# A change to a kernel

A Trainium2 kernel in raw Bass. Each change is traced through the code before it is run; then its result is given, and at the end why.

## The inputs

From the reference program:

~~~python
kernel_name = 'mk_xattn_seq_d2_seqx_r4_e37ab4'
~~~

The reference program's inputs, by name, type and shape:

~~~text
x: float32 [32, 128, 512]
ctx_2048: float32 [32, 128, 512]
mask_Bx1xSxS2_ff0: float32 [32, 1, 128, 128]
L0_xattn_w_qk: float32 [128, 128]
L0_xattn_w_v: float32 [128, 128]
L0_xattn_b_v: float32 [128]
L0_xattn_w_t: float32 [128, 128]
L0_xattn_b_t: float32 [128]
L1_xattn_Wq: float32 [512, 512]
L1_xattn_bq: float32 [512]
L1_xattn_Wk: float32 [512, 128]
L1_xattn_bk: float32 [128]
L1_xattn_Wv: float32 [512, 128]
L1_xattn_bv: float32 [128]
L1_xattn_Wo: float32 [512, 512]
L1_xattn_bo: float32 [512]
L1_xattn_gamma: float32 [512]
L1_xattn_beta: float32 [512]
~~~

## The kernel

This version passes the check below. Parts that the changes do not touch are left out, as marked.

~~~python
from contextlib import ExitStack
import numpy as np
import concourse.bass as bass
from concourse import mybir
F32 = mybir.dt.float32
F32R = mybir.dt.float32r
I32 = mybir.dt.int32
ALU = mybir.AluOpType
ACT = mybir.ActivationFunctionType
AX = mybir.AxisListType
P = 128
B = 32
PAIRS = B // 2
N = 512
KC = N // P
KV = 8
G = 4
HD = 16
SCALE = 0.25
COL_EPS = 1e-7
LN_EPS = 1e-6
ONE = P
A0 = P + 2
X0 = A0 + P
CW = X0 + P
BW = P + 2
MROWS = 2 * G * 2
C_ID = 0
C_KVMASK = C_ID + P
C_ONES = C_KVMASK + KV
C_GMASK = C_ONES + 2 * 2 * HD
C_SEL = C_GMASK + G
C_ODD = C_SEL + KV
C_MODD = C_ODD + 2
C_LN = C_MODD + 2
LN_CONSTANTS = (1.0 / N, LN_EPS, 0.25, -0.5, 1.5)
C_ALL = C_LN + len(LN_CONSTANTS)
GEN_USES = (
# ... lines 39 to 43 left out
WIDE_USES = (
# ... lines 45 to 51 left out
    + [("en12", 1), ("en13", 1)] + [(f"st1{kv}", 2) for kv in range(4, KV)]
    + [(f"b{j}{h}", 1) for j in range(2) for h in range(2)]
)
GEN_SLOTS, WIDE_SLOTS = 2, 4
def ring(uses, slots, stages, stages_before):
    now = [n for n, s in uses if s in stages]
    before = [n for n, s in uses if s in stages_before]
    assert len(now) % slots == 0 and len(before) % slots == 0
    plan = {}
    for at, name in enumerate(now):
        if at >= slots:
            plan[name] = (at % slots, now[at - slots], 0)
        elif before:
            plan[name] = (at % slots, before[len(before) - slots + at], 1)
        else:
            plan[name] = (at % slots, None, 0)
    return plan
def build_xattn(nc, x, ctx, mask, w_qk, w_v, w_t, b_t, Wq, Wk, Wv, Wo, bo, gamma, beta, columns, consts, out):
    es = ExitStack()
    with es:
        def sb(name, shape, dt=F32):
            return es.enter_context(nc.sbuf_tensor(name, shape, dt))
        def ps(name, shape):
            return es.enter_context(nc.psum_tensor(name, shape, F32))
        cst = sb("cst", [P, C_ALL])
        ident = cst[:, C_ID:C_ID + P]
        kvmask = cst[:, C_KVMASK:C_KVMASK + KV]
        ones_eo = cst[:, C_ONES:C_ONES + 4 * HD].rearrange("p (o c) -> p o c", o=2)
        gmask = cst[0:64, C_GMASK:C_GMASK + G]
        parity = cst[:, C_ODD:C_ODD + 2]
        row_parity = cst[96:96 + MROWS, C_MODD:C_MODD + 2]
        sel_f = cst[0:64, C_SEL:C_SEL + KV]
        per_n, ln_eps, quarter, minus_half, three_halves = (
            cst[:, c:c + 1].broadcast_to([P, 2]) for c in range(C_LN, C_ALL))
        sel = sb("sel", [2 * G * KV, KV], F32R)
        ident_r = sb("ident_r", [P, P], F32R)
        cols = sb("cols", [P, G + 3])
        bq_raw, bk_s, bv_s, b0_s = cols[:, 0:G], cols[:, G:G + 1], cols[:, G + 1:G + 2], cols[:, G + 2:G + 3]
        gram_h = sb("gram_h", [P, P], F32R)
        gram_l = sb("gram_l", [P, P], F32R)
        cw_h = sb("cw_h", [P, CW], F32R)
        cw_l = sb("cw_l", [P, CW], F32R)
        cb_s = sb("cb_s", [P, CW])
        att = sb("att", [P, 2, KC, N])
        setup = att[:].rearrange("p a b n -> p (a b n)")
        cw_s = setup[:, 4 * N:4 * N + CW]
        wqk_s, wv_s, wt_s, wtT_s = (setup[:, 5 * N + n * P:5 * N + (n + 1) * P] for n in range(4))
        late = sb("late", [P, 2, 2, N])
        stage_w = late[:].rearrange("p a b n -> p (a b) n")
        wq_h = sb("wq_h", [P, KC, G, P], F32R)
        wq_l = sb("wq_l", [P, KC, G, P], F32R)
        wkv_h = sb("wkv_h", [P, 2, KC, P], F32R)
        wkv_l = sb("wkv_l", [P, 2, KC, P], F32R)
        wo_h = sb("wo_h", [P, G, N], F32R)
        wo_l = sb("wo_l", [P, G, N], F32R)
        bq_s = sb("bq_s", [P, G])
        bo_b = sb("bo_b", [P, N])
        gamma_b = sb("gamma_b", [P, N])
        beta_b = sb("beta_b", [P, N])
        mask_sums = sb("mask_sums", [P, 2])
        flag_col = sb("flag_col", [P, 2])
        flag_i = sb("flag_i", [1, 1], I32)
        xs = sb("xs", [P, 2, N])
        ys = sb("ys", [P, 2, N])
        mk = sb("mk", [P, 2, P])
        xh = sb("xh", [P, 2, N], F32R)
        xl = sb("xl", [P, 2, N], F32R)
        yh = sb("yh", [P, 2, N], F32R)
        yl = sb("yl", [P, 2, N], F32R)
        zh = sb("zh", [P, 2, N], F32R)
        zl = sb("zl", [P, 2, N], F32R)
        ta = sb("ta", [P, 2, KC, CW])
        negmax = sb("negmax", [P, 2, KC])
        rowsum = sb("rowsum", [P, 2, KC])
        rowinv = sb("rowinv", [P, 2, KC])
        colneg = sb("colneg", [P, 2, KC])
        colinv = sb("colinv", [P, 2, KC])
        x2 = sb("x2", [P, KC, 2, P])
        x2h = sb("x2h", [P, KC, 2, P], F32R)
        x2l = sb("x2l", [P, KC, 2, P], F32R)
        eth, etl = x2h, x2l
        kh = sb("kh", [P, 2, P], F32R)
        kl = sb("kl", [P, 2, P], F32R)
        kbh = sb("kbh", [P, 2, KV, P], F32R)
        kpl = sb("kpl", [P, 2, 2, P], F32R)
        qstack = sb("qstack", [P, KV // 2, 2, G, P], F32R)
        kstack = sb("kstack", [P, 2, KV, P], F32R)
        vts = sb("vts", [P, 2, P])
        v2 = sb("v2", [P, 2, KV, 2 * HD])
        qh = sb("qh", [P, 2, G, P], F32R)
        ql = sb("ql", [P, 2, G, P], F32R)
        maxima = sb("maxima", [P, 2, G * KV])
        mrow = sb("mrow", [P, 2, KV // 2, 2, 2 * G], F32R)
        mrep = sb("mrep", [2 * G * KV, G, P], F32R)
        prob = sb("prob", [P, KV, G * P])
        stage_o = prob[:, 0:G]
        stage_kv = x2[:].rearrange("p a j l -> p (a j l)").rearrange("p (w k c) -> p w k c", w=2, k=KC)
        all_masks = prob[:].rearrange("p k n -> p (k n)")
        res, outb = late[:, 0], late[:, 1]
        at = sb("at", [P, N])
        ath = sb("ath", [P, G, P], F32R)
        atl = sb("atl", [P, G, P], F32R)
        bns = sb("bns", [P, 2, 6])
        mv = sb("mv", [P, 2, 2])
        nv = sb("nv", [P, 8, 2])
        yi = sb("yi", [P, 2], I32)
        wide = ps("wide", [P, WIDE_SLOTS, N])
        gen = ps("gen", [P, GEN_SLOTS, N])
        den = ps("den", [P, N])
        outt = ps("outt", [P, N])
        SEMS = dict(
            xh_done=2, x_split=2, yh_done=2, y_split=2, kb_done=2, kp_done=1, ta_done=4, tv_done=2, xrb_done=2, gam_done=2, out_ready=2, ln_var=6, ln_step=13,
            z_ps=2, tva_ps=8, et_ps=2, k_ps=1, v_ps=1, vt_ps=2, en_ps=8, b_ps=4,
            q_ps=4, r_ps=2, mx_ps=16, m_ps=2, st_ps=16, den_ps=2, o_ps=2, wo_ps=2,
            zh_done=2, exp_done=8, ta_raw=8, eth_done=2, kh_done=1, vts_done=1, v2_done=4, x2h_done=2,
            qh_done=4, xr_done=2, prob_done=16, ath_done=2, nrm_done=2,
            zl_done=2, negmax_done=8, rowinv_done=2, colneg_done=2, colinv_done=2, pre_done=8,
            x2_done=2, x2l_done=2, etl_done=2, kl_done=1, ql_done=4, max_done=16, mrow_done=4, mrep_done=2, dinv_done=2,
            at_done=2, atl_done=2, res_done=2, bns_done=2, ln_sums=1, ln_guess=1,
        )
        sem = {k: es.enter_context(nc.semaphore(k)) for k in SEMS}
        x_in = es.enter_context(nc.semaphore("x_in"))
        y_in = es.enter_context(nc.semaphore("y_in"))
        mask_in = es.enter_context(nc.semaphore("mask_in"))
        qstack_in = [es.enter_context(nc.semaphore(f"qstack_in{p}")) for p in range(KV // 2)]
        kstack_in = es.enter_context(nc.semaphore("kstack_in"))
        out_sem = [es.enter_context(nc.semaphore(f"out_done{j}")) for j in range(2)]
        cst_in = es.enter_context(nc.semaphore("constants_in"))
        wqk_in = es.enter_context(nc.semaphore("wqk_in"))
        w0_in = es.enter_context(nc.semaphore("layer0_weights_in"))
        wkv_in = es.enter_context(nc.semaphore("wkv_in"))
        wq_in = es.enter_context(nc.semaphore("wq_in"))
        wo_in = es.enter_context(nc.semaphore("wo_in"))
        rows_in = es.enter_context(nc.semaphore("rows_in"))
        allmask_in = es.enter_context(nc.semaphore("allmask_in"))
        setup_pe = es.enter_context(nc.semaphore("setup_pe"))
        setup_dve = es.enter_context(nc.semaphore("setup_dve"))
        cw_ready = es.enter_context(nc.semaphore("cw_ready"))
        wkv_high = es.enter_context(nc.semaphore("wkv_high"))
        wkv_ready = es.enter_context(nc.semaphore("wkv_ready"))
        wq_high = es.enter_context(nc.semaphore("wq_high"))
        wq_ready = es.enter_context(nc.semaphore("wq_ready"))
        wo_high = es.enter_context(nc.semaphore("wo_high"))
        wo_ready = es.enter_context(nc.semaphore("wo_ready"))
        mask_sums_done = es.enter_context(nc.semaphore("mask_sums_done"))
        flag_marks = es.enter_context(nc.semaphore("flag_marks"))
        flag_ps = es.enter_context(nc.semaphore("flag_ps"))
        last_rows = es.enter_context(nc.semaphore("last_rows"))
        flag_ready = es.enter_context(nc.semaphore("flag_ready"))
        zeros_ready = es.enter_context(nc.semaphore("zeros_ready"))
        def wait(eng, name, pair, n):
            value = pair * SEMS[name] + (n + 1)
            if isinstance(value, int) and value <= 0:
                return
            eng.wait_ge(sem[name], value)
        RELEASE = {}
# ... lines 208 to 226 left out
        def plans(stages, before):
            return {**ring(GEN_USES, GEN_SLOTS, stages, before), **ring(WIDE_USES, WIDE_SLOTS, stages, before)}
        def slot(plan, name):
            return plan[name][0]
        def wait_slot(eng, plan, name, i):
            _, prev, back = plan[name]
            if prev is not None:
                signal, n, stage = RELEASE[prev]
                wait(eng, signal, i - back + 1 - stage, n)
        START = plans((0,), ())
        FIRST = plans((0, 1), (0,))
        SECOND = plans((0, 1, 2), (0, 1))
        FULL = plans((0, 1, 2), (0, 1, 2))
        NEXT_TO_LAST = plans((1, 2), (0, 1, 2))
        LAST = plans((2,), (1, 2))
        block = es.enter_context(nc.Block())
        @block.sync
        def _(sp):
            def load_x(pair):
                sp.dma_start(xs[:], x[bass.ts(pair, 2)].rearrange("b c n -> c b n")).then_inc(x_in, 16)
            def load_y(pair):
                sp.dma_start(ys[:], ctx[bass.ts(pair, 2)].rearrange("b c n -> c b n")).then_inc(y_in, 16)
            def load_mask(pair):
                sp.dma_start(mk[:], mask[bass.ts(pair, 2)].rearrange("b o l s -> l (b o) s")).then_inc(mask_in, 16)
            def store(pair, j):
                sp.dma_start(out[bass.ds(pair * 2 + j, 1)].rearrange("b l h -> l b h"),
                             outb[:, j:j + 1, :]).then_inc(out_sem[j], 16)
            def stack_q(q):
                wait(sp, "ql_done", q, G - 1)
                wait(sp, "st_ps", q - 1, 15)
                for p in range(KV // 2):
                    for part, src in enumerate((qh, ql, qh)):
                        sp.dma_start(qstack[32 * part:32 * part + 32, p].bitcast(F32),
                                     src[32 * p:32 * p + 32].bitcast(F32)).then_inc(qstack_in[p], 16)
            def stack_maxima(q):
                wait(sp, "mrep_done", q, 1)
                for p in range(KV // 2):
                    sp.dma_start(qstack[96:96 + MROWS, p, 1].bitcast(F32),
                                 mrep[MROWS * p:MROWS * (p + 1)].bitcast(F32)).then_inc(qstack_in[p], 16)
            def stack_k(i):
                wait(sp, "kb_done", i, 1)
                wait(sp, "kp_done", i, 0)
                wait(sp, "st_ps", i - 1, 15)
                for p in range(KV // 2):
                    rows, heads = slice(32 * p, 32 * p + 32), slice(2 * p, 2 * p + 2)
                    for part, src in enumerate((kbh[rows, :, heads], kbh[rows, :, heads], kpl[rows])):
                        sp.dma_start(kstack[32 * part:32 * part + 32, :, heads].bitcast(F32),
                                     src.bitcast(F32)).then_inc(kstack_in, 16)
            def iteration(i, load_next, s1, s2, s3, setup=False):
                if load_next:
                    wait(sp, "x_split", i, 1)
                    load_x(i + 1)
                if setup:
                    sp.dma_start(stage_w, Wq.rearrange("(k p) n -> p k n", p=P)).then_inc(wq_in, 16)
                    for dst, src in ((bo_b, bo), (gamma_b, gamma), (beta_b, beta)):
                        sp.dma_start(dst[:], src.partition_broadcast(P)).then_inc(rows_in, 16)
                    sp.wait_ge(mask_sums_done, 1)
                    sp.dma_start(stage_o, Wo.rearrange("(g p) n -> p g n", g=G)).then_inc(wo_in, 16)
                if s2:
                    stack_q(i - 1)
                    stack_maxima(i - 1)
                if s3:
                    for j in range(2):
                        if j == 1 and isinstance(i, int) and i == PAIRS + 1:
                            sp.wait_ge(last_rows, 3)
                        else:
                            wait(sp, "out_ready", i - 2, j)
                        store(i - 2, j)
                if s1:
                    if not isinstance(i, int) or i > 0:
                        sp.wait_ge(mask_in, i * 16)
                    wait(sp, "st_ps", i - 1, 15)
                    load_mask(i)
                if load_next:
                    wait(sp, "y_split", i, 1)
                    wait(sp, "et_ps", i, 1)
                    load_y(i + 1)
                if s1:
                    stack_k(i)
            sp.dma_start(wqk_s, w_qk).then_inc(wqk_in, 16)
            load_x(0)
            sp.dma_start(cst[:], consts).then_inc(cst_in, 16)
            for dst, src in ((wt_s, w_t), (wv_s, w_v), (cols[:], columns),
                             (cb_s[:, A0:A0 + P], b_t.partition_broadcast(P))):
                sp.dma_start(dst, src).then_inc(w0_in, 16)
            load_y(0)
            sp.dma_start(stage_kv[:, 0], Wk.rearrange("(k p) n -> p k n", p=P)).then_inc(wkv_in, 16)
            sp.dma_start(stage_kv[:, 1], Wv.rearrange("(k p) n -> p k n", p=P)).then_inc(wkv_in, 16)
            sp.dma_start(all_masks, mask.rearrange("b o l s -> (b o l s)").rearrange("(p f) -> p f", p=P)
                         ).then_inc(allmask_in, 16)
            iteration(0, True, True, False, False, setup=True)
            iteration(1, True, True, True, False)
            iteration(2, True, True, True, True)
            with sp.Fori(3, PAIRS - 1) as i:
                iteration(i, True, True, True, True)
            iteration(PAIRS - 1, False, True, True, True)
            iteration(PAIRS, False, False, True, True)
            iteration(PAIRS + 1, False, False, False, True)
            for j in range(2):
                sp.wait_ge(out_sem[j], 16 * PAIRS)
        @block.gpsimd
        def _(pool):
            one_col = ones_eo[:, 0, 0:1].broadcast_to([P, N])
            nc.gpsimd.memset(v2[:], 0.0).then_inc(zeros_ready, 1)
            def split_x(i, j):
                if j == 0:
                    pool.wait_ge(x_in, i * 16 + 16)
                wait(pool, "tva_ps", i - 1, 4 * j + 3)
                nc.gpsimd.tensor_tensor(xh[:, j], xs[:, j], one_col, ALU.mult).then_inc(sem["xh_done"], 1)
                wait(pool, "xh_done", i, j)
                nc.gpsimd.tensor_tensor(xl[:, j], xs[:, j], xh[:, j].bitcast(F32), ALU.subtract
                                        ).then_inc(sem["x_split"], 1)
            def split_y(i, j):
                if j == 0:
                    pool.wait_ge(y_in, i * 16 + 16)
                wait(pool, "en_ps", i - 1, 4 * j + 3)
                nc.gpsimd.tensor_tensor(yh[:, j], ys[:, j], one_col, ALU.mult).then_inc(sem["yh_done"], 1)
                wait(pool, "yh_done", i, j)
                nc.gpsimd.tensor_tensor(yl[:, j], ys[:, j], yh[:, j].bitcast(F32), ALU.subtract
                                        ).then_inc(sem["y_split"], 1)
            def spread_k(i):
                wait(pool, "kl_done", i, 0)
                wait(pool, "st_ps", i - 1, 15)
                for j in range(2):
                    shape = [P, KV, P]
                    nc.gpsimd.tensor_tensor(kbh[:, j], kh[:, j].bitcast(F32).unsqueeze(1).broadcast_to(shape),
                                            kvmask.unsqueeze(2).broadcast_to(shape), ALU.mult
                                            ).then_inc(sem["kb_done"], 1)
                shape = [P, 2, 2, P]
                nc.gpsimd.tensor_tensor(kpl[:], kl[:].bitcast(F32).unsqueeze(2).broadcast_to(shape),
                                        parity.unsqueeze(1).unsqueeze(3).broadcast_to(shape), ALU.mult
                                        ).then_inc(sem["kp_done"], 1)
            def add_bias(i, j, h):
                wait(pool, "ta_raw", i, 4 * j + 2 * h + 1)
                part = ta[:, j, 2 * h:2 * h + 2]
                nc.gpsimd.tensor_tensor(part, part, cb_s[:].unsqueeze(1).broadcast_to([P, 2, CW]), ALU.add
                                        ).then_inc(sem["ta_done"], 1)
            def scale_values(i, j):
                wait(pool, "rowinv_done", i, j)
                wait(pool, "ta_done", i, 2 * j + 1)
                part = ta[:, j, :, 0:BW]
                nc.gpsimd.tensor_tensor(part, part, rowinv[:, j].unsqueeze(2).broadcast_to([P, KC, BW]), ALU.mult
                                        ).then_inc(sem["tv_done"], 1)
            def residual_bias(q, j):
                wait(pool, "xr_done", q, j)
                nc.gpsimd.tensor_tensor(res[:, j], res[:, j], bo_b[:], ALU.add).then_inc(sem["xrb_done"], 1)
            def scale_shift(q, j):
                wait(pool, "nrm_done", q, j)
                nc.gpsimd.tensor_tensor(outb[:, j], outb[:, j], gamma_b[:], ALU.mult).then_inc(sem["gam_done"], 1)
                wait(pool, "gam_done", q, j)
                nc.gpsimd.tensor_tensor(outb[:, j], outb[:, j], beta_b[:], ALU.add).then_inc(sem["out_ready"], 1)
            def variance(q):
                step = [0]
                def link(ins):
                    ins.then_inc(sem["ln_var"], 1)
                    wait(pool, "ln_var", q, step[0])
                    step[0] += 1
                op = nc.gpsimd.tensor_tensor
                v, t, dev = nv[:, 0], nv[:, 4], nv[:, 5]
                wait(pool, "bns_done", q, 1)
                wait(pool, "nrm_done", q - 1, 1)
                op(mv[:], bns[:, :, 1:3], bns[:, :, 4:6], ALU.add)
                link(op(dev, bns[:, :, 1], bns[:, :, 4], ALU.subtract))
# ... lines 390 to 396 left out
            def newton_root(q):
                step = [0]
                def link(ins):
                    ins.then_inc(sem["ln_step"], 1)
                    wait(pool, "ln_step", q, step[0])
                    step[0] += 1
                op = nc.gpsimd.tensor_tensor
                half, t, dev, shift = nv[:, 1], nv[:, 4], nv[:, 5], nv[:, 7]
                wait(pool, "ln_guess", q, 0)
                for old, new in ((yi[:].bitcast(F32), nv[:, 2]), (nv[:, 2], nv[:, 3]), (nv[:, 3], nv[:, 6])):
                    link(op(t, old, old, ALU.mult))
# ... lines 408 to 411 left out
            def iteration(i, s1, s2, s3, split_next):
                if s3:
                    variance(i - 2)
                if split_next:
                    split_x(i + 1, 0)
                if s3:
                    newton_root(i - 2)
                if s1:
                    for j in range(2):
                        add_bias(i, j, 0)
                        add_bias(i, j, 1)
                if split_next:
                    split_x(i + 1, 1)
                if s2:
                    residual_bias(i - 1, 0)
                    residual_bias(i - 1, 1)
                if s3:
                    scale_shift(i - 2, 0)
                if s1:
                    scale_values(i, 0)
                if s3 and (s1 or s2):
                    scale_shift(i - 2, 1)
                if s1:
                    scale_values(i, 1)
                    spread_k(i)
                if split_next:
                    split_y(i + 1, 0)
                    split_y(i + 1, 1)
            pool.wait_ge(cst_in, 16)
            for j in range(2):
                split_x(0, j)
            for j in range(2):
                split_y(0, j)
            iteration(0, True, False, False, True)
            pool.wait_ge(wo_high, 1)
            nc.gpsimd.tensor_tensor(wo_l[:], stage_o, wo_h[:].bitcast(F32), ALU.subtract).then_inc(wo_ready, 1)
            pool.wait_ge(rows_in, 16 * 3)
            iteration(1, True, True, False, True)
            iteration(2, True, True, True, True)
            with pool.Fori(3, PAIRS - 1) as i:
                iteration(i, True, True, True, True)
            iteration(PAIRS - 1, True, True, True, False)
# ... lines 454 to 456 left out
        def _(pe):
            mm = nc.tensor.matmul
            pe.wait_ge(wqk_in, 16)
            mm(gen[:, 0, 0:P], wqk_s, wqk_s, start=True, stop=True)
            pe.wait_ge(w0_in, 16 * 4)
            pe.wait_ge(cst_in, 16)
            nc.tensor.transpose(den[:, 0:P], wt_s, ident).then_inc(setup_pe, 1)
            pe.wait_ge(setup_dve, 2)
            mm(wide[:, 0, 0:P], wv_s, wtT_s, start=True, stop=True)
            mm(outt[:, 0:P], b0_s.broadcast_to([P, P]), wtT_s, start=True, stop=True).then_inc(setup_pe, 1)
            pe.wait_ge(setup_dve, 3)
            def z_project(i, plan, j):
                wait(pe, "x_split", i + 1, j)
                wait_slot(pe, plan, f"z{j}", i)
                o = gen[:, slot(plan, f"z{j}")]
                mm(o, gram_h[:], xh[:, j], start=True, stop=False)
                mm(o, gram_h[:], xl[:, j], start=False, stop=False)
                mm(o, gram_l[:], xh[:, j], start=False, stop=True).then_inc(sem["z_ps"], 1)
            def tva_project(i, plan, j, k):
                name = f"tva{j}{k}"
                wait_slot(pe, plan, name, i)
                o = wide[:, slot(plan, name)]
                a, b = xh[:, j, bass.ts(k, P)], xl[:, j, bass.ts(k, P)]
                mm(o[:, 0:CW], a, cw_h[:], start=True, stop=False)
                mm(o[:, 0:CW], b, cw_h[:], start=False, stop=False)
                mm(o[:, 0:X0], a, cw_l[:, 0:X0], start=False, stop=True).then_inc(sem["tva_ps"], 1)
            def energy(i, plan, j, n):
                name = f"en{j}{n}"
                if n == 0:
                    wait(pe, "zl_done", i, j)
                    wait(pe, "y_split", i, j)
                wait_slot(pe, plan, name, i)
                o = wide[:, slot(plan, name)]
                a, b = yh[:, j, bass.ts(n, P)], yl[:, j, bass.ts(n, P)]
                mm(o, a, zh[:, j], start=True, stop=False)
                mm(o, a, zl[:, j], start=False, stop=False)
                mm(o, b, zh[:, j], start=False, stop=True).then_inc(sem["en_ps"], 1)
            def attend(i, plan, j, h):
                name = f"b{j}{h}"
                if h == 0:
                    wait(pe, "tv_done", i, j)
                wait_slot(pe, plan, name, i)
                for half in range(2):
                    m = 2 * h + half
                    o = wide[:, slot(plan, name), half * 256:half * 256 + BW]
                    for n in range(KC):
                        last = mm(o, att[:, j, n, bass.ts(m, P)], ta[:, j, n, 0:BW], start=n == 0, stop=n == KC - 1)
                last.then_inc(sem["b_ps"], 1)
            def ctx_transpose(i, plan, j):
                name = f"et{j}"
                if j == 0:
                    pe.wait_ge(y_in, i * 16 + 16)
                wait_slot(pe, plan, name, i)
                for k in range(KC):
                    last = nc.tensor.transpose(gen[:, slot(plan, name), bass.ts(k, P)], ys[:, j, bass.ts(k, P)], ident)
                last.then_inc(sem["et_ps"], 1)
            def kv_project(i, plan, name, n, done):
                wait(pe, "etl_done", i, 1)
                wait_slot(pe, plan, name, i)
                o = gen[:, slot(plan, name), 0:2 * P]
                for k in range(KC):
                    mm(o, wkv_h[:, n, k], eth[:, k], start=k == 0, stop=False)
                    mm(o, wkv_h[:, n, k], etl[:, k], start=False, stop=False)
                    last = mm(o, wkv_l[:, n, k], eth[:, k], start=False, stop=k == KC - 1)
                last.then_inc(sem[done], 1)
            def v_transpose(i, plan, j):
                name = f"vt{j}"
                wait(pe, "vts_done", i, 0)
                wait_slot(pe, plan, name, i)
                nc.tensor.transpose(gen[:, slot(plan, name), 0:P], vts[:, j], ident).then_inc(sem["vt_ps"], 1)
            def q_project(q, plan, i, g):
                name = f"q{g}"
                if g == 0:
                    wait(pe, "x2l_done", q, 1)
                wait_slot(pe, plan, name, i)
                o = gen[:, slot(plan, name), 0:2 * P]
                for k in range(KC):
                    mm(o, wq_h[:, k, g], x2h[:, k], start=k == 0, stop=False)
                    mm(o, wq_h[:, k, g], x2l[:, k], start=False, stop=False)
                    last = mm(o, wq_l[:, k, g], x2h[:, k], start=False, stop=k == KC - 1)
                last.then_inc(sem["q_ps"], 1)
            def residual_transpose(q, plan, i, j):
                name = f"r{j}"
                wait(pe, "x2_done", q, j)
                wait_slot(pe, plan, name, i)
                for k in range(KC):
                    last = nc.tensor.transpose(gen[:, slot(plan, name), bass.ts(k, P)], x2[:, k, j], ident)
                last.then_inc(sem["r_ps"], 1)
            def max_scores(q, plan, i, j, g, half, masked):
                name = f"mx{j}{g}{half}"
                if half == 0:
                    wait(pe, "ql_done", q, g)
                if g == 0 and half == 0:
                    wait(pe, "kb_done", q, j)
                wait_slot(pe, plan, name, i)
                o = wide[:, slot(plan, name)]
                last = mm(o, qh[:, j, g], kbh[:, j, 4 * half:4 * half + 4], start=True, stop=not masked)
                if masked:
                    last = mm(o, ident, mk[:, j].unsqueeze(1).broadcast_to([P, 4, P]), start=False, stop=True)
                last.then_inc(sem["mx_ps"], 1)
            def max_spread(q, plan, i, j):
                name = f"m{j}"
                wait(pe, "mrow_done", q, 2 * j + 1)
                wait_slot(pe, plan, name, i)
                mm(gen[0:64, slot(plan, name)], mrow[:, j].rearrange("p a t m -> p (a t m)"), ident_r[:].unsqueeze(1).broadcast_to([P, G, P]), start=True, stop=True).then_inc(sem["m_ps"], 1)
            def scores(q, plan, i, j, kv, masked):
                name = f"st{j}{kv}"
                if kv == 0:
                    wait(pe, "mrep_done", q, j)
                if j == 0 and kv == 0:
                    pe.wait_ge(kstack_in, (q + 1) * 16 * 3 * (KV // 2))
                if kv % 2 == 0:
                    pe.wait_ge(qstack_in[kv // 2], q * 16 * 4 + 16 * (3 + j))
                wait_slot(pe, plan, name, i)
                o = wide[:, slot(plan, name)]
                rows = 96 + j * MROWS
                last = mm(o, kstack[0:rows, j, kv], qstack[0:rows, kv // 2, j], start=True, stop=j == 1 and not masked)
                if j == 0:
                    last = mm(o, sel[:, kv:kv + 1].broadcast_to([2 * G * KV, P]), mrep[:], start=False,
                              stop=not masked)
                if masked:
                    last = mm(o, mk[:, j], ident.unsqueeze(1).broadcast_to([P, G, P]), start=False, stop=True)
                last.then_inc(sem["st_ps"], 1)
            def weigh(q, j, dst, operand, done):
                wait(pe, "prob_done", q, 8 * j + 7)
                wait(pe, "at_done", q, j - 1)
                for odd in range(2):
                    for p in range(KV // 2):
                        last = mm(dst[32 * p:32 * p + 32, :], operand(2 * p + odd, odd), prob[:, 2 * p + odd],
                                  start=odd == 0, stop=odd == 1, tile_position=(0, 32 * p))
                last.then_inc(sem[done], 1)
            def denominators(q, j):
                weigh(q, j, den, lambda kv, odd: ones_eo[:, odd], "den_ps")
            def values(q, j):
                if j == 0:
                    wait(pe, "v2_done", q, 3)
                weigh(q, j, outt, lambda kv, odd: v2[:, j, kv], "o_ps")
            def out_project(q, plan, i, j):
                name = f"wo{j}"
                if isinstance(i, int) and i == 1 and j == 0:
                    pe.wait_ge(wo_ready, 1)
                wait(pe, "atl_done", q, j)
                wait_slot(pe, plan, name, i)
                o = gen[:, slot(plan, name)]
                for g in range(G):
                    mm(o, ath[:, g], wo_h[:, g], start=g == 0, stop=False)
                    mm(o, ath[:, g], wo_l[:, g], start=False, stop=False)
                    last = mm(o, atl[:, g], wo_h[:, g], start=False, stop=g == G - 1)
                last.then_inc(sem["wo_ps"], 1)
            def iteration(i, plan, s0, s1, s2, masked):
                q = i - 1
                def both_max_scores(j, g):
                    max_scores(q, plan, i, j, g, 0, masked)
                    max_scores(q, plan, i, j, g, 1, masked)
# ... lines 611 to 655 left out
                if s2:
                    scores(q, plan, i, 1, 4, masked)
                    scores(q, plan, i, 1, 5, masked)
                    if s1:
                        out_project(q, plan, i, 0)
                    scores(q, plan, i, 1, 6, masked)
                    scores(q, plan, i, 1, 7, masked)
                if s1:
                    if isinstance(i, int) and i == 0:
                        pe.wait_ge(wkv_ready, 1)
                    kv_project(i, plan, "k", 0, "k_ps")
                    kv_project(i, plan, "v", 1, "v_ps")
                if s2:
                    denominators(q, 1)
                if s0:
                    z_project(i, plan, 0)
                    z_project(i, plan, 1)
                if s2:
                    values(q, 1)
                    if not s1:
                        out_project(q, plan, i, 0)
                if s1:
                    v_transpose(i, plan, 0)
                    v_transpose(i, plan, 1)
                    for j in range(2):
                        attend(i, plan, j, 0)
                        attend(i, plan, j, 1)
                if s2:
                    out_project(q, plan, i, 1)
            iteration(-1, START, True, False, False, False)
            pe.wait_ge(cw_ready, 1)
            iteration(0, FIRST, True, True, False, False)
            pe.wait_ge(flag_marks, 1)
            mm(den[0:1, 0:1], flag_col[:, 0:1], ones_eo[:, 0, 0:1], start=True, stop=False)
            mm(den[0:1, 0:1], flag_col[:, 1:2], ones_eo[:, 0, 0:1], start=False, stop=True).then_inc(flag_ps, 1)
            pe.wait_ge(wq_ready, 1)
            pe.wait_ge(flag_ready, 1)
            any_mask = pe.value_load(flag_i[0:1, 0:1], min_val=0, max_val=1)
            def rest(masked):
                if masked:
                    pe.wait_ge(mask_in, 16)
                iteration(1, SECOND, True, True, True, masked)
                with pe.Fori(2, PAIRS - 1) as i:
                    if masked:
                        pe.wait_ge(mask_in, i * 16)
                    iteration(i, FULL, True, True, True, masked)
                if masked:
                    pe.wait_ge(mask_in, (PAIRS - 1) * 16)
                iteration(PAIRS - 1, NEXT_TO_LAST, False, True, True, masked)
                if masked:
                    pe.wait_ge(mask_in, PAIRS * 16)
                iteration(PAIRS, LAST, False, False, True, masked)
            with pe.If(any_mask > 0):
                rest(True)
            with pe.Else():
                rest(False)
        @block.scalar
        def _(act):
            ident_f, copy_f, exp_f = ACT.Identity, ACT.Copy, ACT.Exp
            def z_high(i, plan, j):
                wait(act, "z_ps", i + 1, j)
                wait(act, "en_ps", i, 4 * j + 3)
                nc.scalar.activation(zh[:, j], gen[:, slot(plan, f"z{j}")], copy_f).then_inc(sem["zh_done"], 1)
            def exp_energy(i, plan, j, n):
                wait(act, "negmax_done", i, 4 * j + n)
                wait(act, "b_ps", i - 1, 2 * j + 1)
                nc.scalar.activation(att[:, j, n], wide[:, slot(plan, f"en{j}{n}")], exp_f,
                                     bias=negmax[:, j, n:n + 1], accum_out=rowsum[:, j, n:n + 1]
                                     ).then_inc(sem["exp_done"], 1)
            def tva_raw(i, plan, j, k):
                wait(act, "tva_ps", i, 4 * j + k)
                wait(act, "b_ps", i - 1, 2 * j + 1)
                wait(act, "x2_done", i - 1, j)
                nc.scalar.activation(ta[:, j, k], wide[:, slot(plan, f"tva{j}{k}"), 0:CW], copy_f
                                     ).then_inc(sem["ta_raw"], 1)
            def ctx_high(i, plan, j):
                wait(act, "et_ps", i, j)
                wait(act, "q_ps", i - 1, 3)
                nc.scalar.activation(eth[:, :, j], gen[:, slot(plan, f"et{j}")].rearrange("p (k s) -> p k s", k=KC),
                                     copy_f).then_inc(sem["eth_done"], 1)
            def k_high(i, plan):
                wait(act, "k_ps", i, 0)
                wait(act, "kb_done", i - 1, 1)
                nc.scalar.activation(kh[:], gen[:, slot(plan, "k"), 0:2 * P].rearrange("p (j s) -> p j s", j=2),
                                     ident_f, bias=bk_s).then_inc(sem["kh_done"], 1)
            def v_biased(i, plan):
                wait(act, "v_ps", i, 0)
                wait(act, "vt_ps", i - 1, 1)
                nc.scalar.activation(vts[:], gen[:, slot(plan, "v"), 0:2 * P].rearrange("p (j s) -> p j s", j=2),
                                     ident_f, bias=bv_s).then_inc(sem["vts_done"], 1)
            def v_place(i, plan, j):
                wait(act, "vt_ps", i, j)
                wait(act, "o_ps", i - 1, 1)
                src = gen[:, slot(plan, f"vt{j}"), 0:P].rearrange("p (k o d) -> p k o d", o=2, d=HD)
                dst = v2[:, j].rearrange("p (k o) c -> p k o c", o=2)
                for odd in range(2):
                    nc.scalar.activation(dst[:, :, odd, HD * odd:HD * odd + HD], src[:, :, odd], copy_f
                                         ).then_inc(sem["v2_done"], 1)
            def x2_high(i, j):
                wait(act, "x2_done", i, j)
                wait(act, "v_ps", i, 0)
                nc.scalar.activation(x2h[:, :, j], x2[:, :, j], copy_f).then_inc(sem["x2h_done"], 1)
            def q_high(q, plan, g):
                wait(act, "q_ps", q, g)
                wait(act, "st_ps", q - 1, 15)
                nc.scalar.activation(qh[:, :, g], gen[:, slot(plan, f"q{g}"), 0:2 * P].rearrange("p (j l) -> p j l", j=2),
                                     ident_f, bias=bq_s[:, g:g + 1]).then_inc(sem["qh_done"], 1)
            def residual(q, plan, j):
                wait(act, "r_ps", q, j)
                wait(act, "nrm_done", q - 1, j)
                nc.scalar.activation(res[:, j], gen[:, slot(plan, f"r{j}")], copy_f).then_inc(sem["xr_done"], 1)
            def exp_scores(q, plan, j, kv):
                wait(act, "st_ps", q, 8 * j + kv)
                if kv == 0:
                    wait(act, "o_ps", q, j - 1)
                    if isinstance(q, int) and q == 0 and j == 0:
                        act.wait_ge(wo_ready, 1)
                nc.scalar.activation(prob[:, kv], wide[:, slot(plan, f"st{j}{kv}")], exp_f
                                     ).then_inc(sem["prob_done"], 1)
            def at_high(q, j):
                wait(act, "at_done", q, j)
                wait(act, "wo_ps", q, j - 1)
                nc.scalar.activation(ath[:], at[:].rearrange("p (g l) -> p g l", g=G), copy_f
                                     ).then_inc(sem["ath_done"], 1)
            def normalise(q, j):
                wait(act, "ln_step", q, 12)
                store_before = q * 16
                if not isinstance(store_before, int) or store_before > 0:
                    act.wait_ge(out_sem[j], store_before)
                nc.scalar.activation(outb[:, j], res[:, j], ident_f, bias=nv[:, 7, j:j + 1], scale=nv[:, 6, j:j + 1]
                                     ).then_inc(sem["nrm_done"], 1)
            def sum_masks(half):
                act.wait_ge(allmask_in, 16)
                part = all_masks[:, half * B * P // 2:(half + 1) * B * P // 2]
                nc.scalar.activation(part, part, ACT.Abs, accum_out=mask_sums[:, half:half + 1]
                                     ).then_inc(mask_sums_done, 1)
# ... lines 792 to 837 left out
                if s1:
                    exp_energy(i, plan, 1, 2)
                    exp_energy(i, plan, 1, 3)
                if s2:
                    exp_scores(q, plan, 1, 6)
                    exp_scores(q, plan, 1, 7)
                if s2 and not s1:
                    at_high(q, 0)
                if setup:
                    sum_masks(0)
                if s1:
                    k_high(i, plan)
                    v_biased(i, plan)
                if s0:
                    z_high(i, plan, 0)
                    z_high(i, plan, 1)
                if s1:
                    v_place(i, plan, 0)
                    v_place(i, plan, 1)
                if setup:
                    act.wait_ge(wq_in, 16)
                    nc.scalar.activation(wq_h[:].rearrange("p k g c -> p k (g c)"), stage_w, copy_f, scale=SCALE
                                         ).then_inc(wq_high, 1)
                    sum_masks(1)
                    act.wait_ge(wo_in, 16)
                    nc.scalar.activation(wo_h[:], stage_o, copy_f).then_inc(wo_high, 1)
                if s2:
                    at_high(q, 1)
                if s1:
                    x2_high(i, 0)
            act.wait_ge(w0_in, 16 * 4)
            act.wait_ge(zeros_ready, 1)
            iteration(-1, START, True, False, False, False)
            iteration(0, FIRST, True, True, False, False, setup=True)
            iteration(1, SECOND, True, True, True, False)
            iteration(2, FULL, True, True, True, True)
            with act.Fori(3, PAIRS - 1) as i:
                iteration(i, FULL, True, True, True, True)
            iteration(PAIRS - 1, NEXT_TO_LAST, False, True, True, True)
            iteration(PAIRS, LAST, False, False, True, True)
            iteration(PAIRS + 1, None, False, False, False, True)
        @block.vector
        def _(dve):
            tt, stt, cp = nc.vector.tensor_tensor, nc.vector.scalar_tensor_tensor, nc.vector.tensor_copy
            nc.vector.memset(cw_s[:, ONE:A0], 0.0)
            nc.vector.memset(cb_s[:, ONE:ONE + 1], 1.0)
            nc.vector.memset(cb_s[:, ONE + 1:ONE + 2], 0.0)
            nc.vector.memset(cb_s[:, X0:CW], 0.0)
            dve.wait_ge(setup_pe, 1)
            cp(gram_h[:], gen[:, 0, 0:P]).then_inc(setup_dve, 1)
            cp(wtT_s, den[:, 0:P]).then_inc(setup_dve, 1)
            dve.wait_ge(setup_dve, 1)
            tt(gram_l[:], gen[:, 0, 0:P], gram_h[:].bitcast(F32), ALU.subtract).then_inc(setup_dve, 1)
            dve.wait_ge(cst_in, 16)
            cp(cw_s[:, X0:CW], ident)
            cp(cw_s[:, A0:X0], den[:, 0:P])
            dve.wait_ge(setup_pe, 2)
            cp(cb_s[:, 0:P], outt[:, 0:P])
            cp(cw_s[:, 0:P], wide[:, 0, 0:P]).then_inc(setup_dve, 1)
            dve.wait_ge(setup_dve, 4)
            cp(cw_h[:], cw_s).then_inc(setup_dve, 1)
            dve.wait_ge(setup_dve, 5)
            tt(cw_l[:], cw_s, cw_h[:].bitcast(F32), ALU.subtract).then_inc(cw_ready, 1)
            def setup_kv_weights():
                cp(sel[:], sel_f)
                cp(ident_r[:], ident)
                cp(kstack[96:96 + MROWS, 1].rearrange("m (p o) s -> m p o s", o=2),
                   row_parity.unsqueeze(1).unsqueeze(3).broadcast_to([MROWS, KV // 2, 2, P]))
                dve.wait_ge(wkv_in, 16 * 2)
                cp(wkv_h[:], stage_kv).then_inc(wkv_high, 1)
                dve.wait_ge(wkv_high, 1)
                tt(wkv_l[:], stage_kv, wkv_h[:].bitcast(F32), ALU.subtract).then_inc(wkv_ready, 1)
            def setup_query_weights():
                dve.wait_ge(w0_in, 16 * 4)
                nc.vector.tensor_scalar(bq_s[:], bq_raw, SCALE, None, ALU.mult)
                dve.wait_ge(wq_high, 1)
                stt(wq_l[:].rearrange("p k g c -> p k (g c)"), stage_w, SCALE,
                    wq_h[:].bitcast(F32).rearrange("p k g c -> p k (g c)"), ALU.mult, ALU.subtract
                    ).then_inc(wq_ready, 1)
            def setup_flag_marks():
                dve.wait_ge(mask_sums_done, 2)
                nc.vector.tensor_scalar(flag_col[:], mask_sums[:], 0.0, None, ALU.not_equal).then_inc(flag_marks, 1)
            def setup_flag_value():
                dve.wait_ge(flag_ps, 1)
                nc.vector.tensor_scalar(flag_i[:], den[0:1, 0:1], 1.0, None, ALU.min).then_inc(flag_ready, 1)
            def z_low(i, plan, j):
                wait(dve, "zh_done", i + 1, j)
                wait(dve, "en_ps", i, 4 * j + 3)
                tt(zl[:, j], gen[:, slot(plan, f"z{j}")], zh[:, j].bitcast(F32), ALU.subtract
                   ).then_inc(sem["zl_done"], 1)
            def energy_max(i, plan, j, n):
                wait(dve, "en_ps", i, 4 * j + n)
                wait(dve, "exp_done", i - 1, 4 * j + n)
                nc.vector.tensor_reduce(negmax[:, j, n:n + 1], wide[:, slot(plan, f"en{j}{n}")],
                                        AX.X, ALU.max, negate=True).then_inc(sem["negmax_done"], 1)
            def row_inverse(i, j):
                wait(dve, "exp_done", i, 4 * j + 3)
                wait(dve, "tv_done", i - 1, j)
                nc.vector.reciprocal(rowinv[:, j], rowsum[:, j]).then_inc(sem["rowinv_done"], 1)
# ... lines 937 to 954 left out
            def x2_low(i, j):
                wait(dve, "x2h_done", i, j)
                wait(dve, "v_ps", i, 0)
                tt(x2l[:, :, j], x2[:, :, j], x2h[:, :, j].bitcast(F32), ALU.subtract).then_inc(sem["x2l_done"], 1)
            def ctx_low(i, plan, j):
                wait(dve, "eth_done", i, j)
                wait(dve, "q_ps", i - 1, 3)
                tt(etl[:, :, j], gen[:, slot(plan, f"et{j}")].rearrange("p (k s) -> p k s", k=KC),
                   eth[:, :, j].bitcast(F32), ALU.subtract).then_inc(sem["etl_done"], 1)
            def k_low(i, plan):
                wait(dve, "kh_done", i, 0)
                wait(dve, "kp_done", i - 1, 0)
                stt(kl[:], gen[:, slot(plan, "k"), 0:2 * P].rearrange("p (j s) -> p j s", j=2), bk_s,
                    kh[:].bitcast(F32), ALU.add, ALU.subtract).then_inc(sem["kl_done"], 1)
            def q_low(q, plan, g):
                wait(dve, "qh_done", q, g)
                wait(dve, "st_ps", q - 1, 15)
                stt(ql[:, :, g], gen[:, slot(plan, f"q{g}"), 0:2 * P].rearrange("p (j l) -> p j l", j=2),
                    bq_s[:, g:g + 1], qh[:, :, g].bitcast(F32), ALU.add, ALU.subtract).then_inc(sem["ql_done"], 1)
            def score_max(q, plan, j, g, half):
                wait(dve, "mx_ps", q, 8 * j + 2 * g + half)
                if g == 0 and half == 0:
                    wait(dve, "mrow_done", q - 1, 2 * j + 1)
                at_head = g * KV + 4 * half
                nc.vector.tensor_reduce(maxima[:, j, at_head:at_head + 4],
                                        wide[:, slot(plan, f"mx{j}{g}{half}")].rearrange("p (b s) -> p b s", s=P),
                                        AX.X, ALU.max, negate=True).then_inc(sem["max_done"], 1)
            def max_split(q, j):
                wait(dve, "max_done", q, 8 * j + 7)
                wait(dve, "m_ps", q - 1, j)
                heads = maxima[:, j].rearrange("x (g p o) -> x p g o", g=G, o=2)
                high, low = (mrow[:, j, :, part].rearrange("x p (g o) -> x p g o", g=G) for part in range(2))
                cp(high, heads).then_inc(sem["mrow_done"], 1)
                wait(dve, "mrow_done", q, 2 * j)
                tt(low, heads, high.bitcast(F32), ALU.subtract).then_inc(sem["mrow_done"], 1)
            def max_rows(q, plan, j):
                wait(dve, "m_ps", q, j)
                wait(dve, "st_ps", q, 8 * j - 1)
                tt(mrep[:], gen[0:64, slot(plan, f"m{j}")].rearrange("p (g l) -> p g l", g=G),
                   gmask.unsqueeze(2).broadcast_to([64, G, P]), ALU.mult).then_inc(sem["mrep_done"], 1)
            def inverse_denominators(q, j):
                wait(dve, "den_ps", q, j)
                wait(dve, "atl_done", q + j - 1, 1 - j)
                nc.vector.reciprocal(at[:], den[:]).then_inc(sem["dinv_done"], 1)
            def weigh_out(q, j):
                wait(dve, "dinv_done", q, j)
                wait(dve, "o_ps", q, j)
                tt(at[:], outt[:], at[:], ALU.mult).then_inc(sem["at_done"], 1)
            def at_low(q, j):
                wait(dve, "ath_done", q, j)
                wait(dve, "wo_ps", q, j - 1)
                tt(atl[:], at[:].rearrange("p (g l) -> p g l", g=G), ath[:].bitcast(F32), ALU.subtract
                   ).then_inc(sem["atl_done"], 1)
            def residual_add(q, plan, j):
                wait(dve, "wo_ps", q, j)
                wait(dve, "xrb_done", q, j)
                tt(res[:, j], gen[:, slot(plan, f"wo{j}")], res[:, j], ALU.add).then_inc(sem["res_done"], 1)
            def row_statistics(q, j):
                wait(dve, "res_done", q, j)
                wait(dve, "ln_var", q - 1, 5)
                nc.vector.bn_stats(bns[:, j], res[:, j]).then_inc(sem["bns_done"], 1)
            def root_guess(q):
                wait(dve, "ln_var", q, 5)
                nc.vector.tensor_scalar(yi[:], nv[:, 0].bitcast(I32), -0.5, 1597463007.0, ALU.mult, ALU.add
                                        ).then_inc(sem["ln_guess"], 1)
            def finish_last_rows():
                q = PAIRS - 1
                wait(dve, "ln_step", q, 12)
                dve.wait_ge(out_sem[1], q * 16)
                nc.vector.tensor_scalar(outb[:, 1], res[:, 1], nv[:, 6, 1:2], nv[:, 7, 1:2], ALU.mult, ALU.add
                                        ).then_inc(last_rows, 1)
                dve.wait_ge(last_rows, 1)
                tt(outb[:, 1], outb[:, 1], gamma_b[:], ALU.mult).then_inc(last_rows, 1)
                dve.wait_ge(last_rows, 2)
                tt(outb[:, 1], outb[:, 1], beta_b[:], ALU.add).then_inc(last_rows, 1)
            def iteration(i, plan, s0, s1, s2, s3, setup=False):
                q = i - 1
                def both_score_max(g):
                    score_max(q, plan, 0, g, 0)
                    score_max(q, plan, 0, g, 1)
# ... lines 1035 to 1115 left out
def shape_constants():
# ... lines 1117 to 1125 left out
    for pair in range(KV // 2):
        for part in range(2):
            for g in range(G):
                for odd in range(2):
                    row = (part * G + g) * 2 + odd
                    c[pair * MROWS + row, C_GMASK + g] = 1.0
                    c[pair * MROWS + row, C_SEL + 2 * pair + odd] = 1.0
                    c[3 * 32 + row, C_MODD + odd] = 1.0
    c[:, C_LN:C_ALL] = LN_CONSTANTS
    return c
def kernel(x, ctx_2048, mask_Bx1xSxS2_ff0, L0_xattn_w_qk, L0_xattn_w_v, L0_xattn_b_v, L0_xattn_w_t, L0_xattn_b_t,
# ... lines 1137 to 1152 left out
    args = [nc.dram_tensor(n, a.shape, mybir.dt.from_np(a.dtype), kind="ExternalInput").ap() for n, a in arrays.items()]
    out = nc.dram_tensor("out_x", (B, P, N), F32, kind="ExternalOutput").ap()
# ... lines 1155 to 1158 left out
~~~

## The check

Each version is built for the chip and then run in the instruction-level simulator with its race detector on. The run must end, and the outputs must be finite and agree with the reference within bounds. A version can fail by a data race, a semaphore race, a deadlock, NaN or inf, wrong values, a read of memory that it has not written, or a refusal by the build. The simulator fills memory that was never written with NaN and refuses most reads of bytes that still belong to an earlier tile. The race detector takes semaphore waits and drains, with what follows from them, as order. Queue order serves between TensorE's matmuls and transposes, except in the row-tile case below; on another engine it does not order a compute instruction's write after an earlier compute instruction's read, whatever the distance. It also counts as data races, when nothing orders them, two engines on one PSUM bank and 32-partition quadrant, reads included; two matmuls from different row tiles of one tiling mode into one bank and quadrant; and two Pool instructions in which different Q7 cores both read or both write the same 16 partitions, the cores being counted from each operand's start partition. A wait on an engine's compute instruction covers its earlier compute instructions. Most reads of SBUF or PSUM bytes last written under another tensor's name are refused, padding included.

## Change 1, to the kernel above

~~~diff
--- before.py
+++ after.py
@@ -80,10 +80,10 @@
         gmask = cst[0:64, C_GMASK:C_GMASK + G]
         parity = cst[:, C_ODD:C_ODD + 2]
         row_parity = cst[96:96 + MROWS, C_MODD:C_MODD + 2]
-        sel_f = cst[0:64, C_SEL:C_SEL + KV]
+        sel_f = cst[:, C_SEL:C_SEL + KV]
         per_n, ln_eps, quarter, minus_half, three_halves = (
             cst[:, c:c + 1].broadcast_to([P, 2]) for c in range(C_LN, C_ALL))
-        sel = sb("sel", [2 * G * KV, KV], F32R)
+        sel = sb("sel", [P, KV], F32R)
         ident_r = sb("ident_r", [P, P], F32R)
         cols = sb("cols", [P, G + 3])
         bq_raw, bk_s, bv_s, b0_s = cols[:, 0:G], cols[:, G:G + 1], cols[:, G + 1:G + 2], cols[:, G + 2:G + 3]
@@ -142,7 +142,7 @@
         ql = sb("ql", [P, 2, G, P], F32R)
         maxima = sb("maxima", [P, 2, G * KV])
         mrow = sb("mrow", [P, 2, KV // 2, 2, 2 * G], F32R)
-        mrep = sb("mrep", [2 * G * KV, G, P], F32R)
+        mrep = sb("mrep", [P, G, P], F32R)
         prob = sb("prob", [P, KV, G * P])
         stage_o = prob[:, 0:G]
         stage_kv = x2[:].rearrange("p a j l -> p (a j l)").rearrange("p (w k c) -> p w k c", w=2, k=KC)
@@ -327,6 +327,8 @@
         @block.gpsimd
         def _(pool):
             one_col = ones_eo[:, 0, 0:1].broadcast_to([P, N])
+            nc.gpsimd.memset(mrep[64:P].bitcast(F32), 0.0).then_inc(zeros_ready, 1)
+            pool.wait_ge(zeros_ready, 1)
             nc.gpsimd.memset(v2[:], 0.0).then_inc(zeros_ready, 1)
             def split_x(i, j):
                 if j == 0:
@@ -572,7 +574,7 @@
                 rows = 96 + j * MROWS
                 last = mm(o, kstack[0:rows, j, kv], qstack[0:rows, kv // 2, j], start=True, stop=j == 1 and not masked)
                 if j == 0:
-                    last = mm(o, sel[:, kv:kv + 1].broadcast_to([2 * G * KV, P]), mrep[:], start=False,
+                    last = mm(o, sel[:, kv:kv + 1].broadcast_to([P, P]), mrep[:], start=False,
                               stop=not masked)
                 if masked:
                     last = mm(o, mk[:, j], ident.unsqueeze(1).broadcast_to([P, G, P]), start=False, stop=True)
@@ -684,6 +686,7 @@
                     out_project(q, plan, i, 1)
             iteration(-1, START, True, False, False, False)
             pe.wait_ge(cw_ready, 1)
+            pe.wait_ge(zeros_ready, 2)
             iteration(0, FIRST, True, True, False, False)
             pe.wait_ge(flag_marks, 1)
             mm(den[0:1, 0:1], flag_col[:, 0:1], ones_eo[:, 0, 0:1], start=True, stop=False)
@@ -866,7 +869,7 @@
                 if s1:
                     x2_high(i, 0)
             act.wait_ge(w0_in, 16 * 4)
-            act.wait_ge(zeros_ready, 1)
+            act.wait_ge(zeros_ready, 2)
             iteration(-1, START, True, False, False, False)
             iteration(0, FIRST, True, True, False, False, setup=True)
             iteration(1, SECOND, True, True, True, False)
@@ -990,7 +993,7 @@
             def max_rows(q, plan, j):
                 wait(dve, "m_ps", q, j)
                 wait(dve, "st_ps", q, 8 * j - 1)
-                tt(mrep[:], gen[0:64, slot(plan, f"m{j}")].rearrange("p (g l) -> p g l", g=G),
+                tt(mrep[0:64], gen[0:64, slot(plan, f"m{j}")].rearrange("p (g l) -> p g l", g=G),
                    gmask.unsqueeze(2).broadcast_to([64, G, P]), ALU.mult).then_inc(sem["mrep_done"], 1)
             def inverse_denominators(q, j):
                 wait(dve, "den_ps", q, j)
~~~

### Trace

1. The hunks, in order.
   - `sel_f` becomes `cst[:, C_SEL:C_SEL + KV]`, 128 rows instead of 64. `sel` becomes `[P, KV]` F32R.
   - `mrep` becomes `[P, G, P]` F32R, up from 64 rows.
   - Pool gains `memset(mrep[64:P].bitcast(F32), 0.0)` with +1 on `zeros_ready`, and a Pool wait for 1. The `v2` memset follows with its own +1.
   - In `scores`, the second matmul's stationary operand becomes `sel[:, kv:kv + 1].broadcast_to([P, P])`; its moving operand `mrep[:]` now has 128 rows.
   - PE gains `pe.wait_ge(zeros_ready, 2)` before `iteration(0, ...)`.
   - ScalarE's wait on `zeros_ready` goes from 1 to 2.
   - `max_rows` writes `mrep[0:64]` instead of `mrep[:]`.

2. Shapes of `sel`. The write is `cp(sel[:], sel_f)`: [128, 8] from [128, 8], so the shapes agree. The matmul contracts 128 rows of stationary [128, 128] (step 0 in the free dimension, as before) against moving [128, 4, 128], which is 512 columns. The output `o` is one slot of `wide`, 512 fp32, one 2 KiB bank. Contraction 128 and N 512 are within the array's limits. The second dimension of `sel` is indexed by `kv` from 0 to 7, below `KV` = 8.

3. Does `sel` hold defined values in rows 64 to 127? `sp.dma_start(cst[:], consts)` fills all 128 rows of `cst`, and VectorE runs `dve.wait_ge(cst_in, 16)` before the setup copies. The printed loop of `shape_constants` sets `C_SEL` at row `pair * MROWS + row`. With `MROWS` = 16, pair 3 and row 15 the last row is 63, so rows 64 to 127 get nothing there. The array's creation is in left-out lines. Whatever finite value sits there, it is multiplied by rows 64 to 127 of `mrep`. If those are 0.0, the added products are 0 and the sum is that of rows 0 to 63. The result therefore rests on the memset, not on the hidden fill.

4. Who writes `mrep` rows 64 to 127 before a matmul reads them? Only the memset: 64 partitions starting at 64, 4 × 128 = 512 fp32 per partition, the whole free extent. `max_rows` writes rows 0 to 63, with `gen[0:64, ...]` and `gmask` (`cst[0:64, ...]`) also 64 rows, so all three operands have [64, 4, 128]. The two writers' partitions are disjoint and together cover 128. Nothing later overwrites the upper half, so the zeros serve every pair. The name under which the bytes are written is `mrep` in both cases.

5. Is the memset ordered before the PE reads? On Pool: memset of `mrep` completes, `zeros_ready` = 1; the wait passes; memset of `v2` completes, `zeros_ready` = 2. PE waits for 2 before `iteration(0, FIRST, ...)`. `scores` runs only under `s2`, first in `iteration(1, SECOND, ...)` inside `rest`, after that wait in program order. Reading `mrep` in pair 0, in a middle trip and in pair 15 is all behind it.

6. Could the value 2 be reached by the wrong increments? There are two printed increments, both on Pool, the second issued only after the first was waited for. Value 1 can only mean the `mrep` memset; value 2 means both. ScalarE's old threshold of 1 would now have meant only `mrep`; the diff raises it to 2, so `v_place` still follows the `v2` zeros. No clear of this semaphore is printed.

7. Could the added waits deadlock? Pool's two memsets stand first on the Pool queue, ahead of `pool.wait_ge(cst_in, 16)`, and need nothing. The Pool wait needs only its own preceding instruction. PE and ScalarE then wait for increments that depend on neither of them.

8. Pool cores. The check counts cores from an operand's start partition. The `mrep` memset starts at 64, so by that count core 0 writes partitions 64 to 79, while the `v2` memset starting at 0 gives those partitions to core 4. These are two different cores writing the same 16 partitions, which would be a race if nothing ordered the two instructions. The Trainium skill's GPSIMD reference says consecutive Pool instructions are no barrier between cores, and asks for a wait on the producer's completion semaphore. `pool.wait_ge(zeros_ready, 1)` is exactly that, placed between the two. Every later Pool instruction is behind it as well, including `split_x(0, 0)`, which starts at partition 0. No conflict remains.

9. Does the wider PE read meet an unordered rewrite of `mrep`? `max_rows` with j = 1 waits `st_ps` at q·16 + 8, so the eight j = 0 score groups, the only users of `mrep[:]` on PE, have finished. With j = 0 it waits q·16, the end of the previous pair. The upper rows are never rewritten, so the added part of the read has no later writer. `stack_maxima` reads rows `MROWS * p` to `MROWS * (p + 1)`, at most 64, unchanged by the larger tensor. The reads by that DMA for pair q end before scores with j = 1 pass `qstack_in` at q·64 + 64, hence before the next pair's j = 0 write.

10. Is the `sel` write ordered before PE? VectorE's `cp(sel[:], sel_f)` precedes `tt(wkv_l...)` with +1 on `wkv_ready` in the same function. PE waits `wkv_ready` in iteration 0, and the check's rule covers earlier instructions of that engine.

11. PSUM. Bank, start flags and column extent of the score group are unchanged: first `start=True` with 96 rows of `kstack`, then `sel` with `start=False`. The first writes the full bank over 128 partitions, so the accumulation adds onto set bits. The contraction depth changes the row extent only; the column tile and the output partitions stay 0 to 127.

12. Is the memset legal? Pool writes SBUF, not PSUM, fp32 by bitcast, with the start aligned to 4 bytes. The F32R operand holds plain fp32 zeros written through a `bitcast(F32)`; 0.0 needs no rounding, and `qstack` and `kstack` are likewise filled through F32 views and read as F32R. Whether the builder checks how an engine write into an F32R tensor was typed is not something the Trainium skill says; it is the only point not closed by a printed line.

13. Space. The allocator reserves a tensor's bytes on all partitions even with fewer rows. `sel` keeps 32 bytes and `mrep` 2 KiB per partition, so the growth is zero.

14. Weighing. The riskiest new access is the PE read of `mrep[64:128]`. It is closed by the memset of those rows and `pe.wait_ge(zeros_ready, 2)`, and the Pool core overlap is closed by the wait for 1. Added products are zero times a finite constant, so values do not change. The small remainder is a possible builder objection to the F32 memset. The forecast is that the version passes.

Verdict before the run: it passes the check (chance of passing: 87 in 100).

### Result

The version passed the check. It also gave the right result on a Trainium2 chip.

## Why change 1 passed

A near version failed with a data race:

~~~text
RaceCondition: Serialization hazard (Pool instruction with Q7 core 0 writing SBUF partitions 64-79 then Pool instruction with Q7 core 4 writing SBUF partitions 64-79): the earlier instruction is Pool instruction #5 and engine Pool is only synchronized with Pool instructions through #4 when the current instruction issues; two Q7 cores both reading, or both writing, the same 16 SBUF partitions at the same time can corrupt data and hang the Pool engine (seen on trn2 hardware). Make the Pool engine wait for the earlier instruction's completion before it issues the current one.
Earlier instruction:
[cut]
~~~

From that version to this one:

~~~diff
--- before.py
+++ after.py
@@ -329,4 +329,5 @@
             one_col = ones_eo[:, 0, 0:1].broadcast_to([P, N])
             nc.gpsimd.memset(mrep[64:P].bitcast(F32), 0.0).then_inc(zeros_ready, 1)
+            pool.wait_ge(zeros_ready, 1)
             nc.gpsimd.memset(v2[:], 0.0).then_inc(zeros_ready, 1)
             def split_x(i, j):
~~~

The easiest break is on Pool. The added `memset(mrep[64:P].bitcast(F32), 0.0)` starts at partition 64, so its core 0 writes partitions 64-79. The `v2` memset starts at 0, so its core 4 writes those same partitions. The tensors differ; the clash is over cores and partitions.

`pool.wait_ge(zeros_ready, 1)` between them makes Pool wait for the first memset's completion. The near version lacks only that line, and its message names core 0 and then core 4 writing partitions 64-79 with Pool not synchronized through the earlier instruction. The message does not print the tensors; the one-line difference makes the two memsets very likely the pair.

The rule comes from the check and the message; the GPSIMD page of the Trainium skill supports it, since consecutive Pool instructions are no barrier between cores and a semaphore wait is needed. In the kernel before the change, no `mrep` memset stood before the one of `v2`.

The other risk is the 128-row read of `mrep`. The memset zeroes rows 64 to 127, `max_rows` rewrites only `mrep[0:64]`, and PE waits for `zeros_ready` at 2, which only both memsets can reach. The zeros cancel the extra rows of `sel` provided those are finite. The version also gave the right result on the chip.

The trace in hindsight. Step 8 decided it: start 64 gives core 0 partitions 64-79, start 0 gives them to core 4, and the wait for 1 separates the two, as the message confirms.

Step 12 is false in "it is the only point not closed by a printed line". The fill of `cst` rows 64 to 127 is also unprinted, and step 3's "not on the hidden fill" overstates: zero times NaN is NaN, so that fill must be finite.

Step 3 rests on the left-out array creation, step 5 on the left-out j = 0 score calls, step 10 on the left-out call of `setup_kv_weights`. The pass settles that the build accepts the F32 memset into an F32R tensor and that the fill does no harm.

To carry over. When a Pool instruction is added next to another, compute which core touches each 16-partition group from each operand's start partition, and look for a completion wait between them even when the tensors are different.
